# A change to a kernel

A Trainium2 kernel in raw Bass. Each change is traced through the code before it is run; then its result is given, and at the end why.

## The inputs

From the reference program:

~~~python
kernel_name = 'mk_perceiver_d1_seqx_r4_8ad4e3'
~~~

The reference program's inputs, by name, type and shape:

~~~text
x: float32 [16, 64, 512]
ctx_512: float32 [16, 1024, 128]
L0_xattn_Wq: float32 [2048, 512]
L0_xattn_w_kc_q: float32 [16, 128, 384]
L0_xattn_w_kc_kv: float32 [16, 128, 128]
L0_xattn_W_qr: float32 [16, 384, 64]
L0_xattn_W_kr: float32 [16, 128, 64]
L0_xattn_Wo: float32 [512, 2048]
L0_attn_w_qkv: float32 [2560, 512]
L0_attn_w_o: float32 [512, 2048]
L0_ffn_gate_weight: float32 [16, 512]
L0_ffn_expert_bias: float32 [16]
L0_ffn_gate_proj: float32 [16, 256, 512]
L0_ffn_up_proj: float32 [16, 256, 512]
L0_ffn_down_proj: float32 [16, 512, 256]
L0_ffn_shared_gate: float32 [256, 512]
L0_ffn_shared_up: float32 [256, 512]
L0_ffn_shared_down: float32 [512, 256]
~~~

## The kernel

This version passes the check below. Parts that the changes do not touch are left out, as marked.

~~~python
from contextlib import ExitStack
import numpy as np
import concourse.bass as bass
from concourse import mybir
F32 = mybir.dt.float32
F32R = mybir.dt.float32r
ALU = mybir.AluOpType
ACT = mybir.ActivationFunctionType
AX = mybir.AxisListType
P = 128
B, S, D = 16, 64, 512
T = B * S
NT = T // P
KC = D // P
EPS = 1e-5
BANK = 512
L, DC, H, R, CQ = 1024, 128, 16, 64, 384
# ... lines 18 to 22 left out
W_A = W_KQ + W_QR + W_Q
W_B = W_KR + W_KV + W_O
HQ, HKV, DH = 32, 4, 64
REP = HQ // HKV
# ... lines 27 to 32 left out
WCH = 5
# ... lines 34 to 41 left out
NE, TOPK, NG, TOPG, I = 16, 4, 4, 2, 256
GS = NE // NG
SCALING = 2.5
NIT = I // P
# ... lines 46 to 62 left out
def f32(ap):
    return ap.bitcast(F32)
# ... lines 65 to 68 left out
def rope_kv(pool, keep, b, j):
# ... lines 70 to 76 left out
    for half in range(2):
        dst = kt.rearrange("p (l h a two) -> p l h a two", h=2, a=quarter, two=2)[:, :, half]
        src = kv.rearrange("p (l h a two) -> p l h a two", h=2, a=quarter, two=2)[:, :, 1 - half]
# ... lines 80 to 84 left out
def build_queries(nc, ctx, sem, t, keep):
    x_d, w_pairs, qe_d = t["x"], t["w_pairs"], t["qe"]
    ident, F, h1T, eps_pow = keep["ident"], keep["F"], keep["h1T"], keep["eps_pow"]
    def sb(name, shape, dt=F32):
        return ctx.enter_context(nc.sbuf_tensor(name, shape, dt))
    XP = 4
    T_AT, C_AT = 4, 6
    raw = [sb(f"wraw{j}", [P, W_A + W_B]) for j in range(2)]
# ... lines 93 to 108 left out
    psT = ctx.enter_context(nc.psum_tensor("psT", [P, BANK], F32))
# ... lines 110 to 130 left out
    def _(sp):
        for a in range(XP):
            part = slice(a * NT // XP, (a + 1) * NT // XP)
            sp.dma_start(x_all[:, part, :], x_d[part].rearrange("t p c -> p t c")).then_inc(x_in[a], 16)
        for j in range(2):
            sp.dma_start(raw[j][:], w_pairs[j]).then_inc(w_in[j], 16)
        sp.dma_start(keep["rope_tab"], t["rope_x"]).then_inc(keep["tab_in"], 16)
        sp.dma_start(keep["kv_raw"], t["ctx"][0]).then_inc(keep["kv_in"], 16)
        sp.sem_inc(stage_out, 32)
        def step(p, j, more):
            if more:
                sp.wait_ge(c_mm, p + 1)
                sp.wait_ge(wB_ready, p + 1)
                sp.dma_start(raw[j][:], w_pairs[p + 2]).then_inc(w_in[j], 16)
# ... lines 145 to 159 left out
    def _(pool):
# ... lines 161 to 168 left out
        def split_low(j, q):
            pool.wait_ge(wB_hi, q + 1)
            pool.tensor_tensor(WB[j].lo, raw[j][:, W_A:], f32(WB[j].hi), ALU.subtract).then_inc(wB_ready, 1)
        pool.sem_inc(keep["rope_done"], 1)
# ... lines 173 to 182 left out
    def _(act):
        def split_high(j, n):
            act.wait_ge(w_in[j], 16 * n)
            act.copy(WB[j].hi, raw[j][:, W_A:]).then_inc(wB_hi, 1)
# ... lines 187 to 227 left out
    def _(dve):
        dve.sem_inc(e_free, 2)
        dve.sem_inc(f_free, 2)
# ... lines 231 to 237 left out
        def norm(tt):
            if tt >= 2:
                dve.wait_ge(h1_turned, tt - 1)
            dve.tensor_scalar(h[tt % 2][:], x_all[:, tt, :], mv[:, tt, 0:1], rstd[:, tt:tt + 1],
                              ALU.subtract, ALU.mult).then_inc(h1_made, 1)
        def fold_c(q):
            dve.wait_ge(c_hi, q + 1)
            dve.tensor_tensor(C.lo[:].rearrange("p k m -> p (k m)"), psC[:],
                              f32(C.hi[:].rearrange("p k m -> p (k m)")), ALU.subtract).then_inc(c_ready, 1)
# ... lines 247 to 249 left out
        for tt in range(NT):
            dve.wait_ge(h1_hi, tt + 1)
            dst = slice(tt * P, (tt + 1) * P)
            dve.tensor_tensor(h1T.lo[:, :, dst], (psE if tt % 2 else psQ)[:, 0, :].rearrange("p (k t) -> p k t", k=KC),
                              f32(h1T.hi[:, :, dst]), ALU.subtract).then_inc(h1_lo, 1)
# ... lines 255 to 258 left out
        def step(p, ahead):
            for half in range(2):
                cols = slice(half * BANK, (half + 1) * BANK)
                dve.wait_ge(q_hi, 2 * p + half + 1)
                dve.tensor_tensor(Q.lo[:, cols], psQ[:, half], f32(Q.hi[:, cols]),
                                  ALU.subtract).then_inc(q_ready, 1)
            for jj in range(2):
                for half in range(2):
                    bs = slice(half * B // 2, (half + 1) * B // 2)
                    dve.wait_ge(e_hi, 4 * p + 2 * jj + half + 1)
                    dve.tensor_tensor(stage_w[:, 1, bs, jj, :], psE[:, half].rearrange("p (b s) -> p b s", s=S),
                                      f32(stage_w[:, 0, bs, jj, :]), ALU.subtract).then_inc(e_free, 1)
                if ahead and jj == 0:
                    fold_c(p + 1)
            for jj in range(2):
                dve.wait_ge(f_hi, 2 * p + jj + 1)
                dst = bass.ds(2 * p + jj, 1)
                dve.tensor_tensor(F.lo[:, dst, :], psF[:, jj:jj + 1], f32(F.hi[:, dst, :]),
                                  ALU.subtract).then_inc(f_free, 1)
# ... lines 278 to 283 left out
    def _(pe):
# ... lines 285 to 292 left out
        def fold_c(q, j):
            pe.wait_ge(t_ready, q + 1)
            for c in range(KC):
                for jj in range(2):
                    at = c * P + jj * R
                    last = pe.matmul(psC[:, at:at + R], wq(raw[j], jj, c), TW[:, jj, :], start=True, stop=True,
# ... lines 299 to 313 left out
        def step(p, j, ahead, n):
# ... lines 315 to 320 left out
            if ahead:
                fold_t(1 - j, n)
            pe.wait_ge(wB_ready, p + 1)
            for jj in range(2):
# ... lines 325 to 330 left out
                if ahead and jj == 0:
                    fold_c(p + 1, 1 - j)
            for jj in range(2):
                pe.wait_ge(f_free, 2 * p + jj + 1)
                kv, wo = W_KR + jj * DC, W_KR + W_KV + jj * D
                mm3(pe, psF[:, jj], WB[j].at(ALL, slice(kv, kv + DC)), WB[j].at(ALL, slice(wo, wo + D)),
# ... lines 337 to 351 left out
def turn_order(c, has_k):
    out = []
    for k in range(LT):
        out.append(("P", k))
        if c >= 2 and has_k and k in K_STEPS:
            out.append(("K", K_STEPS.index(k)))
        if k == R_STEP:
            out.append(("R", 0))
    return out
def turn_counts(has_k):
# ... lines 362 to 364 left out
            at[(c, *what)] = (len(at), split)
            split += what[0] != "R"
# ... lines 367 to 372 stand in the diff
    qe_d = t["qe"].rearrange("a b d p x -> b d a (p x)")
    def sb(name, shape, dt=F32):
        return ctx.enter_context(nc.sbuf_tensor(name, shape, dt))
# ... lines 376 to 385 left out
    XT, X1, HN = sb("x_tile", [P, D]), sb("x1_tile", [P, D]), sb("h2_tile", [P, D])
    H2 = sb("h2T_tile", [P, 2, D])
# ... lines 388 to 391 left out
    psS = [ctx.enter_context(nc.psum_tensor(f"psS{j}", [P, L], F32)) for j in range(2)]
    psT = [ctx.enter_context(nc.psum_tensor(f"psTr{j}", [P, BANK], F32)) for j in range(2)]
    psV = ctx.enter_context(nc.psum_tensor("psV", [P, BANK], F32))
    psX = ctx.enter_context(nc.psum_tensor("psX", [P, BANK], F32))
# ... lines 396 to 407 left out
    AT = {True: turn_counts(True), False: turn_counts(False)}
# ... lines 409 to 420 left out
    w_in, w_hi, w_ready = keep["wqkv_in"], keep["wqkv_hi"], keep["wqkv_ready"]
    block = ctx.enter_context(nc.Block())
    @block.sync
    def _(sp):
        for done in keep["cleared"]:
            sp.sem_clear(done)
# ... lines 427 to 431 left out
        def fill(r):
            sp.dma_start(t["xs_r"][r], t["zeros"]).then_inc(keep["fill_in"], 16)
        for j in range(2):
# ... lines 435 to 442 stand in the diff
                if not last:
                    sp.wait_ge(s_mm, RT * (HB * i + 3 + j))
                    load_qe(2 * i + 2 + j, j)
# ... lines 446 to 453 stand in the diff
        sp.wait_ge(turned, place(NT - 2, 2, "K", 1, True)[0])
        sp.wait_ge(kv_lo, B - 1)
# ... lines 456 to 460 left out
        for j in range(2):
            sp.wait_ge(w_ready, j + 1)
            sp.dma_start(keep["early"][j], t["w_qkv"][2 + j]).then_inc(w_in[2 + j], 16)
    @block.gpsimd
    def _(pool):
        pool.sem_inc(ct_lo, 1)
        def kv_low(b, j):
            pool.wait_ge(kv_hi, b + 1)
            pool.tensor_tensor(KV[j].lo.rearrange("p l d -> p (l d)"), kr[j],
                               f32(KV[j].hi.rearrange("p l d -> p (l d)")), ALU.subtract).then_inc(kv_lo, 1)
        def ctx_low(n, c):
            cols = (slice((c // 2) * H // 2, (c // 2 + 1) * H // 2), slice((c % 2) * S, (c % 2 + 1) * S))
            pool.wait_ge(ct_hi, n + 1)
            pool.tensor_tensor(CT.lo[:, cols[0], cols[1]], CX[:].rearrange("p (h s) -> p h s", s=S),
                               f32(CT.hi[:, cols[0], cols[1]]), ALU.subtract).then_inc(ct_lo, 1)
# ... lines 476 to 479 left out
        def iteration(i, first, last):
            for c in range(HB):
                n, j, hf, has_k, more = halves(i, c, last)
                if c == 3 and not first:
                    root(i - 1)
                if not (first and c == 0):
# ... lines 486 to 490 left out
                if c < 2 and not last:
                    if first:
# ... lines 493 to 501 left out
    def _(act):
        act.sem_inc(exp_done, 2)
        act.sem_inc(x1_out, 16)
        act.sem_inc(h2_out, 16)
# ... lines 506 to 532 left out
        def turned_k(slot, j, q, count):
            act.wait_ge(turned, count)
            act.copy(KT[j].hi[:, q * BANK:(q + 1) * BANK], psT[slot][:]).then_inc(turned_hi, 1)
# ... lines 536 to 542 left out
        def iteration(i, first, last):
            for c in range(HB):
                n, j, hf, has_k, more = halves(i, c, last)
                for k in range(LT):
                    g = place(i, c, "P", k, has_k)
                    slot = AT[has_k][(c, "P", k)][0] % 2
                    act.wait_ge(turned, g[0])
                    wait(act, pv_done, LT * n + k - PTN + 1 if k >= PTN else LT * n - LT + (LT - 2, LT - 1, LT - 3)[k] + 1)
                    act.copy(PT[k % PTN].hi[:], psT[slot][:]).then_inc(turned_hi, 1)
# ... lines 552 to 560 left out
                    if k == R_STEP:
                        g = place(i, c, "R", 0, has_k)
                        slot = AT[has_k][(c, "R", 0)][0] % 2
                        act.wait_ge(turned, g[0])
                        act.copy(RB[:], psT[slot][:]).then_inc(rows_made, 1)
# ... lines 566 to 582 left out
    def _(dve):
        dve.sem_inc(turned_free, 2)
        dve.sem_inc(cx_done, 1)
        dve.sem_inc(x1_made, 1)
        dve.sem_inc(h2_lo, 1)
# ... lines 588 to 591 left out
        def lo_part(hi_count, out, slot, hi):
            dve.wait_ge(turned_hi, hi_count)
            dve.tensor_tensor(out, psT[slot][:], f32(hi), ALU.subtract).then_inc(turned_free, 1)
# ... lines 595 to 602 left out
        def aggregate(tt):
            dve.wait_ge(ln2, 3 * tt + 1)
            dve.sem_inc(ln2_seen, 1)
# ... lines 606 to 609 left out
        def norm(tt):
            dve.wait_ge(rstd2, tt + 1)
            dve.tensor_scalar(HN[:], X1[:], mv[:, 0:1], rstd[:], ALU.subtract, ALU.mult).then_inc(h2_made, 1)
        def h2_low(tt):
            dve.wait_ge(h2_hi, tt + 1)
            dve.tensor_tensor(H2[:, 1, :].bitcast(F32R), psX[:], H2[:, 0, :], ALU.subtract).then_inc(h2_lo, 1)
        LN_STEPS = {(2, 4): residual, (2, 5): stats, (2, 6): aggregate, (2, 7): variance, (3, 0): norm}
        def wqkv_low(c):
            dve.wait_ge(w_hi, c + 1)
            dve.tensor_tensor(W[c].lo, keep["early"][c], f32(W[c].hi), ALU.subtract).then_inc(w_ready, 1)
# ... lines 620 to 654 left out
        for part in LN_STEPS.values():
# ... lines 656 to 658 left out
    def _(pe):
# ... lines 660 to 709 left out
        def iteration(i, first, last):
            for c in range(HB):
                n, j, hf, has_k, more = halves(i, c, last)
                for k in range(LT):
# ... lines 714 to 716 left out
                    if k % 2 == 0 and more:
                        if k == 0 and c == 0:
                            pe.wait_ge(turned_free, FIRST + 2 if first else place(i - 1, 3, "K", 1, True)[2])
# ... lines 720 to 724 left out
                    if c >= 2 and has_k and k in K_STEPS:
                        q = K_STEPS.index(k)
# ... lines 727 to 732 left out
                    heads = HEADS_AT[c].get(k, ()) if c == 3 or not first else ()
# ... lines 734 to 742 left out
                    if not first and (c, k) == TURN_H2_AT:
# ... lines 744 to 746 left out
        tiles(pe, iteration)
        project(NT - 1, range(H // 4, H))
        turn_h2(NT - 1)
# ... lines 750 to 756 stand in the diff
        return ctx.enter_context(nc.sbuf_tensor(name, shape, dt))
    ws = keep["ws"]
    W = [Shared(ws, c * WSZ, (KC, BANK)) for c in range(WCH)]
# ... lines 760 to 766 stand in the diff
    mask_f, mask = sb("mask_f", [P, BANK]), ws[:, AT_CONST:AT_CONST + BANK]
    ident_r = ws[:, AT_CONST + BANK:AT_CONST + BANK + P]
    HT = [shaped(ws[:, AT_KV + j * HTZ:AT_KV + (j + 1) * HTZ], (2, KC, P)) for j in range(2)]
    QR = sb("q_terms", [P, 2, BANK])
    KR = sb("k_terms", [P, 2, HKV * DH])
    QN, KN = sb("q_rope", [P, BANK]), sb("k_rope", [P, HKV * DH])
    QB = [sb(f"qT{j}", [P, REP, 2, S]) for j in range(2)]
    KB = [sb(f"kTs{j}", [P, HKV, S]) for j in range(2)]
    VB = [Shared(ws, AT_VB + j * VBZ, (2, HKV, 2, DH)) for j in range(2)]
# ... lines 776 to 781 left out
    psS = [ctx.enter_context(nc.psum_tensor(f"psSs{j}", [P, REP, S], F32)) for j in range(2)]
    psP = ctx.enter_context(nc.psum_tensor("psP", [P, REP // 2, P], F32))
    psQ = ctx.enter_context(nc.psum_tensor("psQs", [P, BANK], F32))
    psK = ctx.enter_context(nc.psum_tensor("psK", [P, BANK], F32))
    psT, psTk = (ctx.enter_context(nc.psum_tensor(n, [P, BANK], F32)) for n in ("psTq", "psTk"))
    psO = ctx.enter_context(nc.psum_tensor("psO", [P, BANK], F32))
    w_in = keep["wqkv_in"]
    tab_in = sem("tabs_in")
    ht_in, w_hi, w_ready = keep["ht_in"], keep["wqkv_hi"], keep["wqkv_ready"]
# ... lines 791 to 799 left out
    ao_out = keep["ao_out"]
    def order_k(tt):
        return (HKV + 1) * tt
    def order_q(tt, g):
        return (HKV + 1) * tt + g + 1
    def halves(ap):
        return ap.rearrange("p (h two x) -> p h two x", two=2, x=DH // 2)
    def plan(i, v, last):
# ... lines 808 to 813 stand in the diff
        with eng.Fori(1, NT // 2 - 1) as i:
            for v in range(GI):
                step(i, v, False)
        for v in range(GI):
            step(NT // 2 - 1, v, True)
    block = ctx.enter_context(nc.Block())
    @block.sync
    def _(sp):
# ... lines 822 to 833 stand in the diff
                    sp.wait_ge(ao_out[j], 16 * HKV)
                for j in range(2):
                    sp.dma_start(keep["early"][j].rearrange("p k c -> p (k c)"),
                                 t["ao"][j].rearrange("p h x -> p (h x)")).then_inc(keep["a_in"][j], 16)
            if g == 1 and ahead(GI):
                sp.wait_ge(q_mm, u + 3)
                if isinstance(u, int) and u == 1:
                    sp.wait_ge(keep["h2_out"], 16 * NT + 16)
                sp.dma_start(f32(HT[v // HKV]).rearrange("p a k x -> p a (k x)"),
# ... lines 843 to 851 stand in the diff
                         AO[j][:].rearrange("p (a x) -> p a x", x=P)).then_inc(ao_out[j], 16)
        turns(sp, step)
        store(NGRP - 1, NT - 1, HKV - 1, 1)
    @block.gpsimd
    def _(pool):
# ... lines 857 to 878 left out
        def step(i, v, last):
            u, tt, g, ahead = plan(i, v, last)
            if ahead(3):
# ... lines 882 to 895 stand in the diff
            pool.wait_ge(wo_in[c], 16)
            pool.tensor_copy(WO[c].hi, wo_raw[c]).then_inc(wo_hi, 1)
        turns(pool, step)
    @block.scalar
    def _(act):
        def high(c):
            act.wait_ge(w_in[c], 16)
            act.copy(W[c].hi, raw[c]).then_inc(w_hi, 1)
        def turned(order, dst, n):
            act.wait_ge(t_mm, order + 1)
            src = (psT if n == REP else psTk)[:, 0:n * DH].rearrange("p (h b s) -> p h b s", b=2, s=S)
            for a in range(2):
                for b in range(2):
                    rows = slice(b * DH, (b + 1) * DH)
                    to = dst[rows, a:n:2, b, :] if n == REP else dst[rows, a:n:2, :]
                    act.copy(to, src[a * DH:(a + 1) * DH, :, b, :]).then_inc(t_out, 1)
# ... lines 912 to 916 left out
        def v_high(tt, dst):
            act.wait_ge(k_terms, 3 * tt + 3)
            wait(act, pv_mm, HKV * (tt - 1))
            for b in range(2):
                v = psK[b * S:(b + 1) * S, HKV * DH:].rearrange("p (g x) -> p g x", x=DH)
                for a in range(2):
                    act.copy(dst.hi[a * S:(a + 1) * S, b, :, a, :], v).then_inc(v_hi, 1)
        def attn_out(u, i, v):
            act.wait_ge(pv_mm, u + 1)
            wait(act, ao_out[v % 2], 16 * (GI // 2 * i + v // 2))
# ... lines 927 to 933 left out
        turned(order_k(0), KB[0], HKV)
# ... lines 935 to 939 left out
        def step(i, v, last):
            u, tt, g, ahead = plan(i, v, last)
            if g == 1 and ahead(3):
                v_high(tt + 1, VB[1 - v // HKV])
            if ahead(2):
                if g == 2:
                    turned(order_k(tt + 1), KB[1 - v // HKV], HKV)
                turned(order_q(tt + (g + 2) // HKV, (g + 2) % HKV), QB[v % 2], REP)
# ... lines 948 to 950 left out
            if ahead(1):
                exps(u + 1, (v + 1) % 2)
            if isinstance(u, int) and u == 1:
                act.wait_ge(keep["h2_out"], 16 * NT + 16)
            if not (isinstance(u, int) and u == 0):
# ... lines 956 to 959 left out
    def _(dve):
        def terms(src, dst, rows, scaled, made):
            x, cs, sn = halves(src), halves(dst[:, 0]), halves(dst[:, 1])
# ... lines 963 to 973 left out
        def terms_q(u, src=psQ[:]):
# ... lines 975 to 977 left out
        def low(c):
            dve.wait_ge(w_hi, c + 1)
            dve.tensor_tensor(W[c].lo, raw[c], f32(W[c].hi), ALU.subtract).then_inc(w_ready, 1)
# ... lines 981 to 986 left out
        def v_low(tt, dst):
            dve.wait_ge(v_hi, 4 * tt + 4)
            for b in range(2):
                v = psK[b * S:(b + 1) * S, HKV * DH:].rearrange("p (g x) -> p g x", x=DH)
                for a in range(2):
                    rows = slice(a * S, (a + 1) * S)
                    dve.tensor_tensor(dst.lo[rows, b, :, a, :], v, f32(dst.hi[rows, b, :, a, :]),
                                      ALU.subtract).then_inc(v_lo, 1)
# ... lines 995 to 1006 left out
        def step(i, v, last):
            u, tt, g, ahead = plan(i, v, last)
# ... lines 1009 to 1015 left out
            dve.tensor_tensor(PT[v % 2].lo[:], psP[:], f32(PT[v % 2].hi[:]), ALU.subtract).then_inc(p_lo, 1)
            if last and v - 2 in WO_SPLIT:
                c = WO_SPLIT.index(v - 2)
                dve.wait_ge(wo_hi, c + 1)
                dve.tensor_tensor(WO[c].lo, wo_raw[c], f32(WO[c].hi), ALU.subtract).then_inc(wo_lo, 1)
# ... lines 1021 to 1024 left out
            if last and v == GI - 1:
                dve.wait_ge(wo_hi, HQ // 2 // KC + 1)
                dve.tensor_tensor(AS.lo, a_first, f32(AS.hi), ALU.subtract).then_inc(wo_lo, 1)
        turns(dve, step)
    @block.tensor
    def _(pe):
        def product(tt, j, n, c, out, made):
            pe.wait_ge(w_ready, c + 1)
# ... lines 1033 to 1044 left out
        def turn(dst, src, n, made, count, before):
            pe.wait_ge(made, count)
            wait(pe, t_out, before)
            for q in range(n // 2):
                last = pe.transpose(dst[:, q * P:(q + 1) * P], src[:, q * P:(q + 1) * P], ident[:])
            last.then_inc(t_mm, 1)
        def turn_k(tt):
            turn(psTk, KN, HKV, k_roped, tt + 1, 4 * order_k(tt - 1) + 4)
# ... lines 1053 to 1070 left out
        def values(u, tt, g, j, v_of):
# ... lines 1072 to 1074 left out
            for b in range(2):
                tokens = slice(b * S, (b + 1) * S)
                v = tuple(part[:, b, g].rearrange("p a d -> p (a d)") for part in (v_of.hi, v_of.lo))
# ... lines 1078 to 1090 left out
        def step(i, v, last):
            u, tt, g, ahead = plan(i, v, last)
            g1, kt1 = (g + 1) % HKV, (v + 1) // HKV % 2
            t3, g3 = tt + (g + 3) // HKV, (g + 3) % HKV
            j3, n3 = (v + 3) // HKV % 2, i + 1 + (v + 3) // GI
            if ahead(3):
# ... lines 1097 to 1099 left out
                pe.wait_ge(w_ready, g3 + 2)
                pe.wait_ge(ht_in[j3], 16 * n3)
            for k in range(KC):
                if ahead(3):
# ... lines 1104 to 1107 left out
                if ahead(1) and k == 0:
                    scores_mask(u + 1, tt + (g + 1) // HKV, g1, (v + 1) % 2)
                if ahead(1):
                    scores(g1, (v + 1) % 2, kt1, range(2 * k, 2 * k + 2))
            if ahead(2):
                if g == 2:
                    turn_k(tt + 1)
                turn_q(u + 2, tt + (g + 2) // HKV, (g + 2) % HKV)
            turn_probs(u, v % 2)
            if not (isinstance(u, int) and u == 0):
                values(u - 1, tt if g else tt - 1, (g - 1) % HKV, (v - 1) % 2, VB[(v - 1) // HKV % 2])
        turns(pe, step)
        values(NGRP - 1, NT - 1, HKV - 1, 1, VB[1])
SLOT = 2 * (2 * KC * I + NIT * D)
NSLOT = 5
# ... lines 1123 to 1132 stand in the diff
C_CNT = C_E + NE
C_STEP = C_CNT + NT
C_REAL = C_STEP + NE
C_END = C_REAL + NE
def _route_rows(bias):
    tri = (np.arange(NE)[None, :] < np.arange(NE)[:, None]).astype(np.float32)
    tri_g = (np.arange(NG)[None, :] < np.arange(NG)[:, None]).astype(np.float32)
    slot = np.arange(NE) % NSLOT
    step = np.where(np.arange(NE) == NE - 1, 0, np.where(slot == NSLOT - 1, 1 - NSLOT, 1)) * SLOT
# ... lines 1142 to 1145 left out
def build_moe(nc, ctx, sem, t, keep):
    ident, eps_pow = keep["ident"], keep["eps_pow"]
    a_in, fill_in = keep["a_in"], keep["fill_in"]
    nh = HQ // 2
    hh = nh // 2
    gu = 2 * KC * I
    wcol = gu + NIT * D
    def sb(name, shape, dt=F32):
        return ctx.enter_context(nc.sbuf_tensor(name, shape, dt))
    early, ahead = keep["early_all"], keep["ahead_all"]
    acc = sb("acc", [P, NT, D])
# ... lines 1157 to 1162 left out
    HN = sb("h3_rows", [P, HR, D])
# ... lines 1164 to 1198 left out
    pb = [ctx.enter_context(nc.psum_tensor(f"bank{j}", [P, BANK], F32)) for j in range(8)]
# ... lines 1200 to 1202 left out
    WO = [Shared(WS, c * WSZ, (KC, D)) for c in range(nh // KC)]
    a1 = 2 * nh * D
# ... lines 1205 to 1208 left out
    raw = [ahead[:, j * wcol:(j + 1) * wcol] for j in range(2)]
    shared = 3 * SLOT
    hd0 = 2 * SLOT
    Hd = [WS[:, hd0 + j * NIT * T:hd0 + (j + 1) * NIT * T].rearrange("p (i x) -> p i x", x=T) for j in range(2)]
# ... lines 1213 to 1215 left out
    XT = [tuple(part[:, j * KC:(j + 1) * KC, :] for part in (AS0.hi, AS0.lo)) for j in range(2)]
    ht = h3[1][:, KC - 1, :].rearrange("p (j a i x) -> p j a i x", j=2, a=2, i=NIT)
# ... lines 1218 to 1220 left out
    G = [ahead[:, j * BANK:(j + 1) * BANK] for j in range(2 * wcol // BANK)]
# ... lines 1222 to 1224 left out
    con_in, gate_in, raw_in = sem("con_in"), sem("gate_in3"), [sem(f"raw_in{j}") for j in range(2)]
    pool_in = [sem(f"pool_in{j}") for j in range(2)]
    a_hi, a_lo, proj_half = sem("a_hi"), sem("a_lo"), sem("proj_half")
    x2_made, ln3, ln3_seen, rstd3, h3_made = sem("x2_made"), sem("ln3"), sem("ln3_seen"), sem("rstd3"), sem("h3_made")
    h3_turned, h3_hi, h3_lo = sem("h3_turned"), sem("h3_hi"), sem("h3_lo")
    gate_hi, gate_lo, logit_mm, sig_made = sem("gate_hi"), sem("gate_lo"), sem("logit_mm"), sem("sig_made")
    route, sel_made, prefix_mm, pos_made = sem("route"), sem("sel_made"), sem("prefix_mm"), sem("pos_made")
# ... lines 1232 to 1238 stand in the diff
    x_in = [sem(f"xs_in{j}") for j in range(XR)]
    x_turned, xt_hi, xt_lo = sem("x_turned"), sem("xt_hi"), sem("xt_lo")
    g_mm, g_silu, g_prod = sem("g_mm"), sem("g_silu"), sem("g_prod")
# ... lines 1242 to 1245 left out
    M = 2 * NIT
    def turned_cols(tt):
        return slice(tt * P, (tt + 1) * P)
    block = ctx.enter_context(nc.Block())
    @block.sync
    def _(sp):
# ... lines 1252 to 1258 left out
        sp.dma_start(raw[0], t["w_exp"][0]).then_inc(raw_in[0], 16)
        sp.dma_start(raw[1], t["w_exp"][1]).then_inc(raw_in[1], 16)
        sp.dma_start(acc[:, NT // 2:, :], t["x1"][NT // 2:].rearrange("t p c -> p t c")).then_inc(x1_in[1], 16)
        for tt in range(2, NT):
            sp.wait_ge(a_lo, 2 * tt - 2)
            if tt == NT - 1:
                for j in range(2):
                    sp.wait_ge(keep["ao_out"][j], 16 * NGRP // 2)
            sp.dma_start(A[tt % 2], t["ao"][tt]).then_inc(a_in[tt % 2], 16)
            if tt == 4:
                sp.wait_ge(sh_lo, 1)
                sp.dma_start(raw[0], t["w_exp"][2]).then_inc(raw_in[0], 16)
# ... lines 1271 to 1273 left out
        def block_at(i):
            return sp.value_load(tab[0:1, 2 * NTILE + i:2 * NTILE + i + 1], min_val=0, max_val=NBLK - 1)
        def landed(i):
            sp.wait_ge(y_out[i % YR], 16 * (i // YR + 1))
            sp.sem_inc(y_landed, 1)
# ... lines 1279 to 1298 left out
    def _(pool):
        def ao_low(q):
            tt, hf = q // 2, q % 2
            pool.wait_ge(a_hi, q + 1)
            pool.tensor_tensor(AS[q][1], A[tt % 2][:, hf * hh:(hf + 1) * hh, :], f32(AS[q][0]),
                               ALU.subtract).then_inc(a_lo, 1)
# ... lines 1305 to 1309 left out
                pool.wait_ge(pos_made, tt + 1)
            pool.indirect_dma_start(rows, bass.IndirectOffsetOnAxis(ap=pos_i[:, tt, k:k + 1], axis=0),
                                    HN[:, tt % HR, :], None).then_inc(scattered[tt % HR], 16)
# ... lines 1313 to 1323 stand in the diff
        pool.wait_ge(fill_in, 16 * NBLK // NT)
        for tt in range(NT):
            root(tt)
# ... lines 1327 to 1335 left out
                scatter(tt - 2, 3)
        for tt in range(NT - 2, NT):
            for k in range(TOPK):
# ... lines 1339 to 1352 stand in the diff
                pool.wait_ge(d_mm, NT)
            else:
# ... lines 1355 to 1365 stand in the diff
            k, tt = g // NT, g % NT
            if tt == 0:
                e = NE - TOPK + k
                pool.wait_ge(y_landed, pool.value_load(cum_i[0:1, e:e + 1], min_val=1, max_val=NTILE + 1))
                pool.sem_inc(gather_free, 1)
# ... lines 1371 to 1377 left out
    def _(act):
# ... lines 1379 to 1389 left out
        act.sem_inc(a_hi, 1)
# ... lines 1391 to 1393 left out
        for tt in range(NT):
# ... lines 1395 to 1402 left out
            if tt == 1:
                act.wait_ge(raw_in[0], 16)
                act.wait_ge(proj_half, 1)
                act.copy(WS[:, shared:shared + wcol], raw[0]).then_inc(sh_hi, 1)
        h3_high(NT - 1)
        act.wait_ge(proj_half, 2 * NT)
        act.wait_ge(raw_in[1], 16)
        act.copy(WS[:, 0:wcol], raw[1]).then_inc(e0_hi, 1)
        sigmoid(NT - 1)
        for m in range(M):
            cols = slice(m // NIT * BANK, (m // NIT + 1) * BANK)
# ... lines 1414 to 1417 left out
            act.copy(Hd[0][:, m % NIT, cols], HF[m % 2]).then_inc(hid_hi, 1)
# ... lines 1419 to 1422 left out
        def silu(i):
            act.wait_ge(g_mm, i + 1)
            wait(act, g_prod, i - 1)
            act.activation(SG[i % 2][:, 0:I], psG[i % 2][:, 0:I], ACT.Silu).then_inc(g_silu, 1)
        def ht_high(i):
            act.wait_ge(h_turned, i + 1)
            wait(act, tile_done, i)
            act.copy(HT[i % 2][0], psHT[i % 2][:, 0:I].rearrange("p (k x) -> p k x", k=NIT)).then_inc(ht_hi, 1)
# ... lines 1431 to 1445 left out
    def _(dve):
# ... lines 1447 to 1454 left out
        def x2_stats(tt):
# ... lines 1456 to 1460 left out
            dve.sem_inc(ln3_seen, 1)
            dve.bn_stats(st[j][:], x2).then_inc(ln3, 1)
            dve.wait_ge(ln3, 3 * tt + 1)
            dve.sem_inc(ln3_seen, 1)
# ... lines 1465 to 1474 left out
        def h3_low(tt):
            dst = turned_cols(tt)
            dve.wait_ge(h3_hi, tt + 1)
            dve.tensor_tensor(h3[1][:, :, dst], psH[tt % 2][:].rearrange("p (k x) -> p k x", k=KC),
                              f32(h3[0][:, :, dst]), ALU.subtract).then_inc(h3_lo, 1)
# ... lines 1480 to 1522 left out
        def table_cols():
# ... lines 1524 to 1539 left out
            dve.sem_inc(cols_made, 1)
# ... lines 1541 to 1544 left out
        def sort_slots(step):
            big = [P, NT, TOPK, TOPK]
            src, dst = ((pos_all, pos_s), (cw, cw_s))[step > 5]
# ... lines 1548 to 1565 left out
        def hidden_low(m):
            cols = slice(m // NIT * BANK, (m // NIT + 1) * BANK)
            dve.wait_ge(hid_hi, m + 1)
            dve.tensor_tensor(Hd[1][:, m % NIT, cols], HF[m % 2], f32(Hd[0][:, m % NIT, cols]),
                              ALU.subtract).then_inc(hid_lo, 1)
        dve.sem_inc(tile_done, 1)
        dve.sem_inc(y_landed, 1)
        dve.wait_ge(gate_hi, 1)
        dve.tensor_tensor(gate.lo[:], gate_f[:], f32(gate.hi[:]), ALU.subtract).then_inc(gate_lo, 1)
        for j in range(2):
            dve.wait_ge(keep["ao_out"][j], 16 * NGRP // 2)
        free(dve.memset(seen[0][:], 0.0))
        dve.wait_ge(con_in, 64)
        for tt in range(NT):
# ... lines 1580 to 1590 left out
            if tt == 1:
                dve.wait_ge(sh_hi, 1)
                dve.tensor_tensor(WS[:, shared + wcol:shared + 2 * wcol], raw[0], f32(WS[:, shared:shared + wcol]),
                                  ALU.subtract).then_inc(sh_lo, 1)
        last = NT - 1
# ... lines 1596 to 1608 left out
        dve.tensor_tensor(WS[:, wcol:2 * wcol], raw[1], f32(WS[:, 0:wcol]), ALU.subtract).then_inc(e0_lo, 1)
# ... lines 1610 to 1617 left out
        def xt_low(i):
            dve.wait_ge(xt_hi, i + 1)
            dve.tensor_tensor(XT[i % 2][1], psXT[i % 2][:].rearrange("p (k x) -> p k x", k=KC), f32(XT[i % 2][0]),
                              ALU.subtract).then_inc(xt_lo, 1)
        def gated(i):
            dve.wait_ge(g_silu, i + 1)
            wait(dve, h_turned, i - 1)
            dve.tensor_tensor(HF[i % 2][:, 0:I], psG[i % 2][:, I:2 * I], SG[i % 2][:, 0:I], ALU.mult).then_inc(g_prod, 1)
        def ht_low(i):
            dve.wait_ge(ht_hi, i + 1)
            dve.tensor_tensor(HT[i % 2][1], psHT[i % 2][:, 0:I].rearrange("p (k x) -> p k x", k=NIT),
                              f32(HT[i % 2][0]), ALU.subtract).then_inc(ht_lo, 1)
# ... lines 1630 to 1651 left out
    def _(pe):
# ... lines 1653 to 1735 left out
        for tt in range(NT):
            if tt % (NT // 2) == 0:
                pe.wait_ge(hid_lo, (tt // (NT // 2) + 1) * NIT)
            wait(pe, acc_made, tt - 1)
            for k in range(NIT):
                cols = turned_cols(tt)
                last = mm3(pe, psD[tt % 2][:], (Hd[0][:, k, cols], Hd[1][:, k, cols]), shared_w(gu + k * D, D),
                           k == 0, k == NIT - 1)
# ... lines 1744 to 1746 left out
        def gate_up(i, off, ks):
# ... lines 1748 to 1752 left out
            for k in ks:
                w = tuple(WS[:, bass.ds(off + (part * wcol + k * 2 * I), 2 * I)] for part in range(2))
# ... lines 1755 to 1757 left out
        def turn_h(i):
            pe.wait_ge(g_prod, i + 1)
            wait(pe, ht_lo, i - 1)
            for k in range(NIT):
                last = pe.transpose(psHT[i % 2][:, k * P:(k + 1) * P], HF[i % 2][:, k * P:(k + 1) * P], ident[:])
            last.then_inc(h_turned, 1)
        def down(i, off):
# ... lines 1765 to 1768 left out
            for k in range(NIT):
                w = tuple(WS[:, bass.ds(off + (part * wcol + gu + k * D), D)] for part in range(2))
                last = mm3(pe, psD[i % 2][:], (HT[i % 2][0][:, k, :], HT[i % 2][1][:, k, :]), w, k == 0, k == NIT - 1)
            last.then_inc(tile_done, 1)
        before = None
        for i in range(NTILE):
            ready = pe.value_load(tab[0:1, i:i + 1], min_val=1, max_val=NE)
            off = pe.value_load(tab[0:1, NTILE + i:NTILE + i + 1], min_val=0, max_val=(NSLOT - 1) * SLOT)
            pe.wait_ge(w_ready, ready)
# ... lines 1778 to 1788 left out
def build(nc, t):
    outer = ExitStack()
    with outer:
        def sem(name):
            return outer.enter_context(nc.semaphore(name))
        first = ExitStack()
        def sem_first(name):
            keep["cleared"].append(first.enter_context(nc.semaphore(name)))
            return keep["cleared"][-1]
        ident = outer.enter_context(nc.sbuf_tensor("ident", [P, P], F32))
        eps_pow = outer.enter_context(nc.sbuf_tensor("eps_pow", [P, 1], F32))
        keep = {"ident": ident, "eps_pow": eps_pow, "cleared": []}
        early = outer.enter_context(nc.sbuf_tensor("early", [P, 4, LT * DC], F32))
        keep["ws"] = outer.enter_context(nc.sbuf_tensor("w_slots", [P, WS_ALL], F32R))
        keep["early_all"] = early[:].rearrange("p a x -> p (a x)")
        keep["early"] = [early[:, 2 * j:2 * j + 2].rearrange("p a (k c) -> p (a k) c", c=BANK) for j in range(2)]
        keep["kv_raw"], keep["kv_term"] = early[:, 0], early[:, 3]
        keep["rope_tab"] = early[:, 1].rearrange("p (a x) -> p a x", a=2)
# ... lines 1807 to 1813 stand in the diff
            second = attn.enter_context(nc.sbuf_tensor("kv_rope_second", [P, LT * DC], F32))
            keep["kv_rope"] = [early[:, 2], second[:]]
# ... lines 1816 to 1823 stand in the diff
        keep["ahead"] = [ahead[:, c] for c in range(W_AHEAD)]
# ... lines 1825 to 1830 stand in the diff
    kq = w_kc_q.reshape(NP, 2, P, QT, P).transpose(0, 4, 1, 3, 2).reshape(NP, P, W_KQ)
    qr = W_qr.reshape(NP, 2, QT, P, R).transpose(0, 3, 1, 2, 4).reshape(NP, P, W_QR)
    wq = Wq.reshape(NP, 2, P, D).transpose(0, 2, 1, 3).reshape(NP, P, W_Q)
    kr = W_kr.transpose(0, 2, 1).reshape(NP, P, P)
    kv = w_kc_kv.reshape(NP, 2, P, DC).transpose(0, 2, 1, 3).reshape(NP, P, W_KV)
    wo = Wo.T.reshape(NP, 2, P, D).transpose(0, 2, 1, 3).reshape(NP, P, W_O)
# ... lines 1837 to 1852 left out
def kernel(x, ctx_512, L0_xattn_Wq, L0_xattn_w_kc_q, L0_xattn_w_kc_kv, L0_xattn_W_qr, L0_xattn_W_kr,
# ... lines 1854 to 1865 left out
    gu = np.stack([gates, ups], 1).reshape(NE + 1, 2, I, KC, P).transpose(0, 4, 3, 1, 2)
    dn = downs.reshape(NE + 1, D, NIT, P).transpose(0, 3, 2, 1)
    arrays = {
        "x": A(x).reshape(NT, P, D),
# ... lines 1870 to 1882 left out
        "zeros": np.zeros((NT, P, D), np.float32),
        "w_exp": np.concatenate([gu.reshape(NE + 1, P, 2 * KC * I), dn.reshape(NE + 1, P, NIT * D)], 2),
# ... lines 1885 to 1887 left out
    t = {n: nc.dram_tensor(n, a.shape, F32, kind="ExternalInput").ap() for n, a in arrays.items()}
    t["out"] = nc.dram_tensor("out", (NT, P, D), F32, kind="ExternalOutput").ap()
    t["qe"] = nc.dram_tensor("qe", (2, B, P, NP, 2 * S), F32).ap()
    t["x1"] = nc.dram_tensor("x1", (NT, P, D), F32).ap()
# ... lines 1892 to 1897 stand in the diff
    return r.results[0]["out"].reshape(B, S, D)
~~~

## The check

Each version is built for the chip and then run in the instruction-level simulator with its race detector on. The run must end, and the outputs must be finite and agree with the reference within bounds. A version can fail by a data race, a semaphore race, a deadlock, NaN or inf, wrong values, a read of memory that it has not written, or a refusal by the build. The simulator fills memory that was never written with NaN and refuses most reads of bytes that still belong to an earlier tile.

## Change 1, to the kernel above

~~~diff
--- before.py
+++ after.py
@@ -367,6 +367,7 @@
     return at
 TURNS, SPLITS = len(turn_counts(True)), sum(w[1] != "R" for w in turn_counts(True))
 FIRST = 4
+FILLS = 3
 def build_cross(nc, ctx, sem, t, keep):
     ident, F, eps_pow = keep["ident"], keep["F"], keep["eps_pow"]
     kv_d, x_d, x1_d, h2_d = t["ctx"], t["x"], t["x1"], t["h2T"]
@@ -435,8 +436,9 @@
             load_qe(j, j)
         sp.dma_start(XT[:], x_d[0]).then_inc(xt_in, 16)
         def iteration(i, first, last):
+            if not (first or last):
+                fill(FILLS * i - FILLS)
             if not last:
-                fill(2 * i)
                 for j in range(2):
                     load_kv(2 * i + 2 + j)
             for j in range(2):
@@ -446,8 +448,8 @@
                 if j == 0 and not first:
                     sp.wait_ge(x1_made, i + 1)
                     sp.dma_start(XT[:], x_d[i]).then_inc(xt_in, 16)
-            if not last:
-                fill(2 * i + 1)
+                if not (first or last):
+                    fill(FILLS * i - FILLS + 1 + j)
         tiles(sp, iteration)
         sp.wait_ge(rope_done, B + 1)
         sp.dma_start(keep["early"][0], t["w_qkv"][0]).then_inc(keep["wqkv_in"][0], 16)
@@ -750,7 +752,9 @@
 NGRP = NT * HKV
 GI = 2 * HKV
 WO_SPLIT = (2, 3, 4, 5)
-WO_STEPS = (2, 4, 6, 7)
+WO_STEPS = (0, 1, 2, 3)
+PIECES, PIECE = 3, KC * BANK // 2
+PRE_FIRST, PRE_STEP, NPRE = 7, 2, NT - 3
 def build_self(nc, ctx, sem, t, keep):
     ident, wo_in = keep["ident"], keep["wo_in"]
     def sb(name, shape, dt=F32):
@@ -760,7 +764,11 @@
     a_first = keep["early_all"][:, 0:HQ // 4 * P].rearrange("p (h x) -> p h x", x=P)
     raw = keep["early"] + keep["early"] + keep["ahead"][:1]
     tab = sb("rope_s_tab", [P, 2, 3, DH // 2])
-    wo_raw = keep["ahead"] + [sb("wo_last", [P, KC, BANK])[:]]
+    wo_raw = [sb("wo_first", [P, KC, BANK])[:]] + keep["ahead"]
+    sets = [a.rearrange("p k x -> p (k x)") for a in keep["ahead"]]
+    p_raw, p_high = ([a[:, j * PIECE:(j + 1) * PIECE] for a in sets] for j in range(2))
+    p_in, p_out = keep["pre_in"], keep["pre_out"]
+    pre_seen, pre_hi, pre_lo = sem("pre_seen"), sem("pre_hi"), sem("pre_lo")
     WO = [Shared(ws, c * WSZ, (KC, D)) for c in range(HQ // 2 // KC)]
     AS = Shared(ws, AT_A, (HQ // 4, P))
     wo_hi, wo_lo = sem("wo_hi"), sem("wo_lo")
@@ -808,6 +816,14 @@
         def ahead(k):
             return not last or v + k < GI
         return GI * i + v, 2 * i + v // HKV, v % HKV, ahead
+    def group(i, v):
+        return 2 * i - 1 + v // HKV
+    def has_group(i, v, last):
+        return not last and not (isinstance(i, int) and v < HKV)
+    def has_before(i, v):
+        return not (isinstance(i, int) and i == 0) and not (i_last(i) and v >= HKV)
+    def i_last(i):
+        return isinstance(i, int) and i == NT // 2 - 1
     def turns(eng, step):
         for v in range(GI):
             step(0, v, False)
@@ -822,12 +838,15 @@
         sp.dma_start(tab[:], t["rope_s"]).then_inc(tab_in, 16)
         sp.dma_start(mask_f[:], t["mask"]).then_inc(tab_in, 16)
         sp.dma_start(raw[4], t["w_qkv"][4]).then_inc(w_in[4], 16)
+        for done in keep["cleared_later"]:
+            sp.sem_clear(done)
         def step(i, v, last):
             u, tt, g, ahead = plan(i, v, last)
-            if isinstance(u, int) and u in WO_STEPS:
-                c = WO_STEPS.index(u)
-                if c == 0:
-                    sp.wait_ge(w_ready, WCH)
+            pre_moves(i, v, last)
+            if last and v in WO_STEPS:
+                c = WO_STEPS.index(v)
+                if c:
+                    sp.wait_ge(p_out[c - 1], 32 * NPRE)
                 sp.dma_start(wo_raw[c], t["w_o"][:, c * KC:(c + 1) * KC, :]).then_inc(wo_in[c], 16)
             if last and v == 2:
                 for j in range(2):
@@ -843,9 +862,22 @@
                              t["h2T"][tt + 2]).then_inc(ht_in[v // HKV], 16)
             if not (isinstance(u, int) and u == 0):
                 store(u - 1, tt if g else tt - 1, (g - 1) % HKV, (v - 1) % 2)
-            if g == 2 and not last and not isinstance(i, int):
-                r = 2 * NT - 4 + 2 * i + v // HKV
-                sp.dma_start(t["xs_r"][r], t["zeros"]).then_inc(keep["fill_in"], 16)
+        def pre_moves(i, v, last):
+            g = v % HKV
+            if g < PIECES and has_before(i, v):
+                m = group(i, v) - 1
+                sp.wait_ge(pre_lo, PIECES * m + g + 1)
+                for part, src in enumerate((p_high[g], p_raw[g])):
+                    sp.dma_start(t["w_pre"][m, part, g], src).then_inc(p_out[g], 16)
+            if g >= 1 and has_group(i, v, last):
+                m = group(i, v)
+                if isinstance(i, int):
+                    if v == HKV + 1:
+                        sp.wait_ge(w_ready, WCH)
+                else:
+                    sp.wait_ge(p_out[g - 1], 32 * m)
+                sp.dma_start(p_raw[g - 1], t["w_exp"][PRE_STEP * m + PRE_FIRST + 1, :, (g - 1) * PIECE:g * PIECE]).then_inc(
+                    p_in[g - 1], 16)
         def store(u, tt, g, j):
             sp.wait_ge(ao_made, u + 1)
             sp.dma_start(t["ao"][tt, :, g * KC:(g + 1) * KC, :],
@@ -882,14 +914,29 @@
                 if g == 1:
                     rope_k(tt + 1)
                 rope_q(u + 3, tt + (g + 3) // HKV, (g + 3) % HKV)
+            if g == 3 and has_group(i, v, last):
+                pre_low(group(i, v), 0)
+            if g < 2 and has_before(i, v):
+                pre_low(group(i, v) - 1, g + 1)
             if ahead(1):
                 norm(u + 1, (v + 1) % 2)
+            if g >= 2 and has_group(i, v, last):
+                pre_high(group(i, v), g - 2)
+            if g == 0 and has_before(i, v):
+                pre_high(group(i, v) - 1, 2)
             if last and v in WO_SPLIT:
                 wo_high(WO_SPLIT.index(v))
             if last and v == GI - 2:
                 pool.wait_ge(q_mm, NGRP)
                 pool.wait_ge(keep["a_in"][0], 16)
                 pool.tensor_copy(AS.hi, a_first).then_inc(wo_hi, 1)
+        def pre_high(m, j):
+            pool.wait_ge(p_in[j], 16 * m + 16)
+            pool.sem_inc(pre_seen, 1)
+            pool.tensor_copy(p_high[j].bitcast(F32R), p_raw[j]).then_inc(pre_hi, 1)
+        def pre_low(m, j):
+            pool.wait_ge(pre_hi, PIECES * m + j + 1)
+            pool.tensor_tensor(p_raw[j].bitcast(F32R), p_raw[j], p_high[j], ALU.subtract).then_inc(pre_lo, 1)
         def wo_high(c):
             pool.wait_ge(kv_mm, NT)
             pool.wait_ge(q_mm, NGRP - HKV + c)
@@ -1123,10 +1170,13 @@
 NTILE = NT * TOPK + NE - 1
 DUMMY = 2 * NT
 NBLK = NE * NT + DUMMY
-assert NBLK // NT == 2 * NT - 2 + 2 * (NT // 2 - 2)
+assert NBLK // NT == FILLS * (NT - 2)
 XR, YR, HR = 4, 3, 3
 SORT_AT = 8
 ON_WAY = 3
+WHOLE = tuple(PRE_FIRST + PRE_STEP * m for m in range(NPRE))
+SPLIT = tuple(e for e in range(1, NE) if e not in WHOLE)
+assert WHOLE[-1] == NE - 1 and PIECES * PIECE == 2 * KC * I + NIT * D
 C_BIAS, C_TRI, C_TRIG, C_DIAG = 0, NE, NE + NE * NE, NE + NE * NE + NG * NG
 C_K = C_DIAG + GS * GS
 C_E = C_K + TOPK
@@ -1232,7 +1282,7 @@
     scattered, slot_free = [sem(f"scattered{j}") for j in range(HR)], sem("slot_free")
     cols_made, row_mm, table_made = sem("cols_made"), sem("row_mm"), sem("table_made")
     sh_hi, sh_lo, e0_hi, e0_lo = sem("sh_hi"), sem("sh_lo"), sem("e0_hi"), sem("e0_lo")
-    pool_hi, w_ready = sem("pool_hi"), sem("w_ready")
+    pool_hi, w_ready, whole_in = sem("pool_hi"), sem("w_ready"), sem("whole_in")
     a_mm, silu_made, prod_made, hid_hi, hid_lo = (
         sem(n) for n in ("a_mm", "silu_made", "prod_made", "hid_hi", "hid_lo"))
     d_mm, acc_made = sem("d_mm"), sem("acc_made")
@@ -1313,11 +1363,18 @@
         def slot(e):
             at = e % NSLOT * SLOT
             return WS[:, at:at + wcol], WS[:, at + wcol:at + 2 * wcol]
-        def expert_low(e):
-            pool.tensor_tensor(slot(e)[1], raw[(e + 1) % 2], f32(slot(e)[0]), ALU.subtract).then_inc(w_ready, 1)
-        def expert_load(e):
-            pool.wait_ge(w_ready, e - 1)
-            pool.dma_start(raw[(e + 1) % 2], t["w_exp"][e + 1]).then_inc(pool_in[e % 2], 16)
+        def expert_low(e, j):
+            pool.tensor_tensor(slot(e)[1], raw[j % 2], f32(slot(e)[0]), ALU.subtract).then_inc(w_ready, 1)
+        def expert_load(j):
+            pool.wait_ge(w_ready, SPLIT[j - 2] + 1 if j >= 2 else 1)
+            pool.dma_start(raw[j % 2], t["w_exp"][SPLIT[j] + 1]).then_inc(pool_in[j % 2], 16)
+        def whole_load(e):
+            for part in range(2):
+                pool.dma_start(f32(slot(e)[part]).rearrange("p (s c) -> p s c", s=PIECES),
+                               t["w_pre"][WHOLE.index(e), part].rearrange("s p c -> p s c")).then_inc(whole_in, 16)
+        def whole_ready(e):
+            pool.wait_ge(whole_in, 32 * (WHOLE.index(e) + 1))
+            pool.sem_inc(w_ready, 1)
         pool.sem_inc(a_lo, 1)
         ao_low(1)
         ao_low(2)
@@ -1339,14 +1396,19 @@
                 scatter(tt, k)
         pool.wait_ge(e0_lo, 1)
         pool.sem_inc(w_ready, 1)
-        expert_load(2)
+        expert_load(1)
         for e in range(1, NE):
             if e == NSLOT:
                 pool.wait_ge(table_made, 2)
-            if e == 1:
-                pool.wait_ge(raw_in[0], 32)
-            else:
-                pool.wait_ge(pool_in[e % 2], 16 * (e // 2))
+            if e in SPLIT:
+                j = SPLIT.index(e)
+                if j == 0:
+                    pool.wait_ge(raw_in[0], 32)
+                else:
+                    pool.wait_ge(pool_in[j % 2], 16 * ((j + 1) // 2))
+            if e == WHOLE[0]:
+                for j in range(PIECES):
+                    pool.wait_ge(keep["pre_out"][j], 32 * NPRE)
             if e == 1:
                 pool.wait_ge(proj_half, 2 * NT)
             elif e < NSLOT:
@@ -1355,11 +1417,17 @@
                 pool.wait_ge(tile_done, pool.value_load(cum_i[0:1, e - NSLOT:e - NSLOT + 1], min_val=1,
                                                         max_val=NTILE + 1))
             pool.sem_inc(slot_free, 1)
-            pool.tensor_copy(slot(e)[0], raw[(e + 1) % 2]).then_inc(pool_hi, 1)
-            pool.wait_ge(pool_hi, e)
-            expert_low(e)
-            if e + 2 < NE:
-                expert_load(e + 2)
+            if e in WHOLE:
+                whole_load(e)
+                continue
+            pool.tensor_copy(slot(e)[0], raw[j % 2]).then_inc(pool_hi, 1)
+            if e - 1 in WHOLE:
+                whole_ready(e - 1)
+            pool.wait_ge(pool_hi, j + 1)
+            expert_low(e, j)
+            if j + 2 < len(SPLIT):
+                expert_load(j + 2)
+        whole_ready(NE - 1)
         pool.wait_ge(w_ready, NE)
         pool.wait_ge(sorted_made, 1)
         for g in range(NT * TOPK):
@@ -1807,7 +1875,7 @@
         for name in ("tab_in", "kv_in", "rope_part", "rope_done", "fill_in", "x1_out", "h2_out", "wqkv_hi", "wqkv_ready"):
             keep[name] = sem(name)
         for name, n in (("ht_in", 2), ("wqkv_in", HQ // REP + 1), ("wo_in", W_AHEAD + 1), ("a_in", 2),
-                        ("ao_out", 2)):
+                        ("ao_out", 2), ("pre_in", 3), ("pre_out", 3)):
             keep[name] = [sem(f"{name}{j}") for j in range(n)]
         with ExitStack() as attn:
             keep["F"] = Shared(keep["ws"], AT_F, (H, D))
@@ -1816,8 +1884,13 @@
             with ExitStack() as ctx:
                 keep["h1T"] = Shared(keep["ws"], AT_QE, (KC, T))
                 build_queries(nc, ctx, sem_first, t, keep)
+            keep["cleared_later"] = []
+            second_sems = ExitStack()
+            def sem_second(name):
+                keep["cleared_later"].append(second_sems.enter_context(nc.semaphore(name)))
+                return keep["cleared_later"][-1]
             with ExitStack() as ctx:
-                build_cross(nc, ctx, sem, t, keep)
+                build_cross(nc, ctx, sem_second, t, keep)
         first.close()
         ahead = outer.enter_context(nc.sbuf_tensor("w_ahead", [P, W_AHEAD, KC, BANK], F32))
         keep["ahead_all"] = ahead[:].rearrange("p c k x -> p (c k x)")
@@ -1825,6 +1898,7 @@
         keep["gate_f"] = outer.enter_context(nc.sbuf_tensor("gate_f", [P, KC, NE], F32))
         with ExitStack() as ctx:
             build_self(nc, ctx, sem, t, keep)
+        second_sems.close()
         with ExitStack() as ctx:
             build_moe(nc, ctx, sem, t, keep)
 def _pack_pairs(w_kc_q, W_qr, Wq, W_kr, w_kc_kv, Wo):
@@ -1892,6 +1966,7 @@
     t["h2T"] = nc.dram_tensor("h2T", (NT, P, 2, D), F32).ap()
     t["ao"] = nc.dram_tensor("ao", (NT, P, HQ // 2, P), F32).ap()
     t["xs"] = nc.dram_tensor("xs", (NBLK, P, D), F32).ap()
+    t["w_pre"] = nc.dram_tensor("w_pre", (NPRE, 2, PIECES, P, PIECE), F32).ap()
     t["xs_r"] = t["xs"].rearrange("(r b) p c -> r b p c", b=NT)
     build(nc, t)
     r = run(nc, [arrays], core_ids=[0])
~~~

### Trace

1. The hunks, in order.
 - Cross `sp`: the fills move to iterations that are neither first nor last, three each; they touch `xs_r` and `fill_in`.
 - Self constants: `WO_STEPS`, `PIECES`, `PIECE`, `PRE_*`.
 - Self buffers: `wo_raw` is reordered, `p_raw`/`p_high` are halves of `ahead`, and `pre_seen`, `pre_hi`, `pre_lo` are new.
 - `group`, `has_group`, `has_before`, `i_last` are new helpers.
 - Self `sp`: clears `cleared_later`, gains `pre_moves`, moves the `wo` loads to the last turn and drops its fills.
 - Self `pool`: `pre_high` and `pre_low`.
 - MoE: `WHOLE`, `SPLIT`, `whole_in`; `expert_low` and `expert_load` are re-indexed; `whole_load` and `whole_ready` are new, and the expert loop is rewritten.
 - Build: `pre_in`, `pre_out`, `sem_second`, `second_sems`, DRAM `w_pre`.

2. Fills. NT = 8 and NBLK = 16·8 + 16 = 144, so 18 rows are needed. With the loop over i = 1..6, `FILLS * i - FILLS` gives 0, 3, ..., 15, and the j loop adds 1 and 2. Rows 0..17 are each filled once. The MoE wait is 16·144/8 = 288 = 18·16. The body of `tiles` is left out, but the new assert has the same 3·(NT-2) form. This count closes.

3. Group numbers. `group` gives 0 for i=0, v≥4; then 1 and 2 for i=1; 3 and 4 for i=2. `has_before` is false for i=0 and for v≥4 at i=3. Its m is 0, 1 at i=1, then 2, 3 at i=2, and 4 at i=3, v<4. Five groups are opened and five closed, matching NPRE = 5.

4. Could a piece be loaded over unstored bytes? `sp` stores piece g at step g after `pre_lo` reaches 3m+g+1, adding 32 to `p_out[g]`. The next group loads piece g-1 at step g after `p_out[g - 1]` ≥ 32m. For m=3, piece 0: three earlier groups give 96 = 32·3. For m=0 the wait is `w_ready` ≥ 5, so `raw[4]`, which is `ahead[0]`, has been split before its bytes are replaced. `pre_high` writes `p_high[j]` only after `p_in[j]`, which follows the store's completion. This is ordered.

5. Does the Pool stream cycle with `sp`? Pool runs high(m,0) at g=2; low(m,0), high(m,1) at g=3; low(m,1), high(m,2) at the next g=0; low(m,2) at the next g=1. The loads are issued at `sp` steps g=1, 2, 3, each one step before Pool needs them. The stores wait on lows at the previous or the same step, and Pool's input for that step came from an earlier `sp` step. No cycle shows. `pre_lo` rises in the order 3m+j, as the waits assume.

6. Last turn. `wo_raw[1]` is `ahead[0]`; at v=1 `sp` waits `p_out[0]` ≥ 160, and piece 0 of m=4 was stored at v=0. Likewise v=2 and v=3. `wo_first` replaces `wo_last` at equal size. `wo_high(c)` runs at v=c+2, after the load at v=c. This closes.

7. Shapes. KC·BANK/2 = 1024, and 3·1024 = 3072 = 2·4·256 + 2·512. `p_raw` takes columns 0..1023 and `p_high` 1024..2047 of each set. `w_pre[m, part, g]` is [128, 1024]. The expert read is `2m + 8`, that is experts 7, 9, ..., 15; row 16 is the last of 17. The Pool operands are SBUF. `whole_load` writes an F32 view of an F32R slot, the form the `HT` load already uses.

8. Semaphore reuse. Cross semaphores stay held until `second_sems.close()` after self, and `sp` clears them inside self. The cross DMA completions that later blocks wait on, `x1_out` and `h2_out`, are outer semaphores and not cleared. Cross begins with the same kind of clearing for the first stage. No count crosses over in the printed lines.

9. Expert raw buffers. SPLIT = (1,2,3,4,5,6,8,10,12,14). `pool_in[j % 2]` is waited at 16·((j+1)//2): j=1 gives 16, j=2 gives 16, j=3 gives 32. Load j waits `SPLIT[j-2] + 1`: for j=7 that is 7, expert 6's low. No raw half is overwritten early.

10. Whole slots. Expert 7 uses slot 2, after expert 2's tiles by `tile_done`. `w_pre` is read only after every `pre_out` reaches 160. `whole_in` has one pair in flight at a time: 32 is awaited at e=8 before expert 9's pair is issued. The total of `w_ready` is 1 + 10 + 5 = 16 = NE.

11. Are the increments of `w_ready` ordered? It now mixes `expert_low(...).then_inc(w_ready, 1)` with `pool.sem_inc(w_ready, 1)` in `whole_ready`. The Trainium skill, PSUM page, says semaphore operations run on the sequencer, which waits only for earlier engine instructions to be dispatched, so a trailing increment is no completion signal. The ordering must therefore come from a wait or an explicit drain.
 - Expert 6, j=5: `expert_load(7)` follows and waits `w_ready` ≥ 7, so low(6) has finished before whole_ready(7) makes 8.
 - Expert 8, j=6: `expert_load(8)` waits 9. Expert 10, j=7: `expert_load(9)` waits 11. Both close.
 - Expert 12, j=8: `if j + 2 < len(SPLIT)` is 10 < 10, false. No wait on `w_ready` follows low(12). e=13 waits `tile_done` for expert 8 and starts two DMAs; e=14 waits `pool_in` and `tile_done`, issues a copy, then whole_ready(13) waits `whole_in` ≥ 128 and increments.
 - Expert 14, j=9: again no load. whole_load(15) and whole_ready(15) follow with only `tile_done` and `whole_in` waits.

12. Does another line order low(12) before that increment? `tile_done` there counts experts 8 and 9, and `whole_in` counts the DMAs. `pool_hi` is waited only after whole_ready(13). The DMA is issued from Pool behind low(12), and the GpSimd queue is FIFO; but the GPSIMD page says consecutive Pool instructions are no barrier between the eight cores. No printed wait names it.

13. The consequence. PE waits `w_ready` ≥ 13 for expert 12. Either low(12)'s completion or whole_ready(13)'s increment can make the thirteenth count, and likewise 15 for expert 14 against whole_ready(15). The values would usually come out right, since low(12) has a whole load's time to finish.

14. Weighing. Staging, fills, slots and totals close. What remains is the `w_ready` ordering at experts 12/13 and 14/15, where the wait inside `expert_load` drops out. The forecast is a semaphore race, uncertain because a checker may count the intervening Pool DMA as an ordering.

Verdict before the run: it fails with a semaphore race (chance of passing: 45 in 100).

### Result

The version failed with a semaphore race.

~~~text
SemaphoreRace: Pool (I-9426) increments semaphore 253:w_ready from 13 to 14 and is not ordered after PE (I-16453)'s wait for it >= 13, which can be met by Pool (I-9398) (incremented it to 13) and also by this update: on hardware the wait may pass after either.
~~~

## Trying a fix

Step 11 found this. The increment to 13 (I-9398) fits `expert_low(12, 8)`; the one to 14 (I-9426) fits `whole_ready(13)`, unordered after it and after PE's wait for 13. `whole_ready` must first wait for `w_ready` ≥ e, which also covers experts 14/15.

~~~diff
--- before.py
+++ after.py
@@ -1375,4 +1375,5 @@
         def whole_ready(e):
             pool.wait_ge(whole_in, 32 * (WHOLE.index(e) + 1))
+            pool.wait_ge(w_ready, e)
             pool.sem_inc(w_ready, 1)
         pool.sem_inc(a_lo, 1)
~~~

Before `whole_ready(e)` the earlier experts contribute exactly e increments, so the new wait holds the next one behind all that PE's wait for e counts. At e = 7, 9 and 11 `expert_load` already waited for that count. Every awaited low is issued earlier on Pool, so no deadlock should arise, and totals and space are unchanged. The remaining risk is a second race in the staging or the semaphore clearing. Chance of passing: 86 in 100.

The patched version passed the check.

The run confirms that the added wait removes the reported race and that no other is reported on the checked run; the patched version was not run on a chip. The patch cures the ordering inside `whole_ready`. Its wait at e = 13 and 15 supplies the missing order; at 7, 9 and 11 it repeats one that `expert_load` gave. It gives up only the bare increment's freedom to run ahead, and no part of the change.

## Why change 1 failed

An update that could also meet a wait for at least a count must be ordered after that wait or after the increments that the wait counted; the message reports one that is ordered after neither. Before the change, `expert_low` supplied every count after the first, each on completion of a Pool operation, and no bare `sem_inc` on `w_ready` stood between them.

On a chip the sequencer's increment is by itself no completion signal for low(12); the GPSIMD page says consecutive Pool instructions are no barrier between cores. PE could then read an unfinished low half. A `whole_load` and its landing intervene, so whether PE could read an unfinished low half is unclear, not run.

The trace in hindsight. The forecast was right, and step 11 decided it, with step 13 naming the wait that was reported.

Step 5 is loose where it says "the previous or the same step": lows fall at g=3, 0, 1 and stores at the next g=0, 1, 2, always one step later. Step 11's "No wait on `w_ready` follows low(12)" is too wide: `pool.wait_ge(w_ready, NE)` follows the loop, after both increments.

Step 8 names too few of the cross DMA completions that later blocks wait on: `fill_in`, `wqkv_in` and `ht_in` are waited for there too. All three are outer semaphores and not cleared, so its conclusion stands.

Step 2 rested on the left-out `tiles`. The result settles step 14's doubt: the intervening Pool DMA did not count as an ordering. The 15/16 pair was not reported; the patched version covers it too.

To carry over. For each wait for at least a count, check that every increment it does not count and that could also meet it is ordered after that wait or after the increments that it counts. A bare `sem_inc` behind a completion increment on the same engine does not have that order by its place in the code. A wait for the count before it gives the order; check also the trips where a conditional call carrying that wait is skipped.
